# A change to a kernel

A Trainium2 kernel in raw Bass. Each change is traced through the code before it is run; then its result is given, and at the end why.

## The inputs

The reference program's inputs, by name, type and shape:

~~~text
x: float32 [32, 112, 512]
ctx_1024: float32 [32, 375, 256]
pos_1xS: int32 [1, 112]
mask_BxS_ik0: int32 [32, 112]
L0_xattn_W_mem: float32 [512, 256]
L0_xattn_W_gate: float32 [512, 1024]
L0_xattn_b_gate: float32 [512]
L0_xattn_norm_w: float32 [512]
L1_xattn_ln_in_w: float32 [512]
L1_xattn_ln_post_attn_w: float32 [512]
L1_xattn_ln_post_cross_w: float32 [512]
L1_xattn_v_qkv: float32 [512, 1536]
L1_xattn_l_qkv: float32 [512, 1536]
L1_xattn_v_dense: float32 [512, 512]
L1_xattn_l_dense: float32 [512, 512]
L1_xattn_cq_w: float32 [512, 256]
L1_xattn_ckv_w: float32 [256, 512]
L1_xattn_cdense_w: float32 [256, 512]
L1_xattn_v_gate: float32 [512, 1376]
L1_xattn_v_up: float32 [512, 1376]
L1_xattn_v_down: float32 [1376, 512]
L1_xattn_l_gate: float32 [512, 1376]
L1_xattn_l_up: float32 [512, 1376]
L1_xattn_l_down: float32 [1376, 512]
~~~

## The kernel

This version passes the check below. Parts that the changes do not touch are left out, as marked.

~~~python
from contextlib import ExitStack
import concourse.bass as bass
from concourse import mybir
F32 = mybir.dt.float32
F32R = mybir.dt.float32r
BF16 = mybir.dt.bfloat16
I32 = mybir.dt.int32
ALU = mybir.AluOpType
ACT = mybir.ActivationFunctionType
AX_X = mybir.AxisListType.X
P = 128
BATCHES, SEQ, DIM = 32, 112, 512
CTX, CDIM = 375, 256
NB = 4
GROUPS = BATCHES // NB
NT = NB * SEQ
KT = DIM // P
CT = CDIM // P
HEADS, HD = 16, 32
CHD = 16
QUADS = HEADS // 4
KC, NKC = 125, 3
CPAD = NB * CTX + 4
CEVEN = CTX + 1
# ... lines 25 to 30 left out
TILES = BATCHES * SEQ // TILE + 1
TB = TILE // P
TOKENS = BATCHES * SEQ
ID, COS, SIN = DIM, DIM + 4, DIM + 36
ROW = DIM + 68
SLOT_CONSTS = 52
RING = 8
# ... lines 38 to 57 left out
        self.sem, self.base = sem, base
# ... lines 59 to 62 left out
        self.sem, self.count = sem, 0
# ... lines 64 to 66 left out
    def now(self):
        return self.sem, self.count
def split_products(pe, out, w_hi, w_lo, x_hi, x_lo, start, stop):
    first = pe.matmul(out, w_hi, x_hi, start=start, stop=False)
    pe.matmul(out, w_hi, x_lo, start=False, stop=False)
    return first, pe.matmul(out, w_lo, x_hi, start=False, stop=stop)
def build_xattn(nc, x_t, mem_t, mem_n, mem_e, weights, e_weights, q_weights, w_gate_mem, w_mem, b_gate,
                norms, norm0_row, pos, rope_tables, identity_in, causal_in, head_masks, head_rows, mask_rows,
                slot_consts, before_in, rows, qkv, ctx_rows, h_rows, cq_rows, cd_rows, out_rows):
    with ExitStack() as ctx:
        def sb(name, shape, dt=F32):
            return ctx.enter_context(nc.sbuf_tensor(name, shape, dt))
        def sem(name):
            return ctx.enter_context(nc.semaphore(name))
        ps = ctx.enter_context(nc.psum_tensor("ps", [P, 8, 512], F32))
# ... lines 82 to 92 left out
        def rv(at, shape, parts=P):
            return part(r_arena, at, shape, parts)
        def fv(at, shape, parts=P):
            return part(f_arena, at, shape, parts)
        def both(at, shape):
            n = 1
            for s in shape:
                n *= s
            return rv(at, shape), rv(at + n, shape)
        w_raw = fv(0, (RING, 512))
        w_hi, w_lo = both(0, (RING, 512))
        ident, ident_b = sb("ident", [P, P]), sb("ident_b", [P, P], BF16)
        causal = sb("causal", [SEQ, NB, SEQ], BF16)
        norm_w, norm0 = sb("norm_w", [P, 4, KT]), sb("norm0", [P, DIM])
        gate_b, half_b = sb("gate_b", [P, KT]), sb("half_b", [P, KT])
        cmask, hmask, minus_half = sb("cmask", [P, 2]), sb("hmask", [P, QUADS]), sb("minus_half", [P, NB])
# ... lines 109 to 111 left out
        cos_sin = sb("cos_sin", [SEQ, 64])
# ... lines 113 to 120 left out
        def low(engine, out, source, high):
            return engine.tensor_tensor(out, source, high.bitcast(F32), ALU.subtract)
        w_loaded = [sem(f"w_loaded{i}") for i in range(RING)]
        w_hi_made, w_lo_made, product = sem("w_hi_made"), sem("w_lo_made"), sem("product")
        def ring_load(sp, m, row):
            if m >= RING:
                sp.wait_ge(w_lo_made, m - RING + 1)
            sp.dma_start(w_raw[:, m % RING, :], row).then_inc(w_loaded[m % RING], 16)
        def chunk_at(base, c):
            return weights[bass.ds(base + c, 1)].rearrange("o p f -> (o p) f")
        def ring_high(act, m):
            if m >= M_END:
                return
            act.wait_ge(w_loaded[m % RING], 16 * (m // RING + 1))
            if m >= RING + A_CHUNKS:
                act.wait_ge(product, m - RING - A_CHUNKS + 1)
            elif m >= RING:
                act.wait_ge(a_gate, KT * GROUPS)
            act.copy(w_hi[:, m % RING, :], w_raw[:, m % RING, :]).then_inc(w_hi_made, 1)
        def ring_low(pool, m):
# ... lines 141 to 143 left out
            low(pool, w_lo[:, m % RING, :], w_raw[:, m % RING, :], w_hi[:, m % RING, :]).then_inc(w_lo_made, 1)
        def ring_chunk(pe, m):
            pe.wait_ge(w_lo_made, m + 1)
            return w_hi[:, m % RING, :], w_lo[:, m % RING, :]
        a_gate = sem("a_gate")
# ... lines 149 to 158 stand in the diff
        pos_i, row_i = fv(17000, (SEQ,), SEQ).bitcast(I32), fv(17112, (SEQ,), SEQ).bitcast(I32)
        pos_f, pos_neg, row_f = (fv(at, (SEQ,), SEQ) for at in (17224, 17336, 17448))
        causal_raw = fv(17560, (NB, SEQ), SEQ)
        mask_sb = fv(18008, (2, BATCHES), SEQ).bitcast(I32)
# ... lines 163 to 186 stand in the diff
            for m in range(RING):
                ring_low(pool, m)
            pool.wait_ge(slots_made, 1)
            for n in range(TB):
                slot = bass.IndirectOffsetOnAxis(pad_slot[:, n:n + 1], 0)
                pool.indirect_dma_start(rows_flat, slot, tok[:, n, :], None).then_inc(pads_scattered, 16)
# ... lines 193 to 222 stand in the diff
            pe.wait_ge(tot_made, 1)
# ... lines 224 to 285 stand in the diff
        a_pt, a_pt_made, a_am, a_am_hi, a_am_lo = (sem(n) for n in ("a_pt", "a_pt_made", "a_am", "a_am_hi", "a_am_lo"))
        a_mc, a_mc_made, a_tanh, a_fused = (sem(n) for n in ("a_mc", "a_mc_made", "a_tanh", "a_fused"))
        a_turned, a_squared, a_mean, a_powered = sem("a_turned"), sem("a_squared"), sem("a_mean"), sem("a_powered")
        a_named, a_tok, a_scattered = sem("a_named"), sem("a_tok"), sem("a_scattered")
# ... lines 290 to 295 stand in the diff
        l_hi, l_lo = both(23424, (KT, NT))
        def turn_bank(b):
            return (6, 7, 4, 5)[b]
        def mc_bank(t):
            return (2, 3, 0, 1)[t]
# ... lines 301 to 317 stand in the diff
            load_x(1)
            for g in range(1, GROUPS):
                load_memory_t(g)
# ... lines 321 to 325 left out
        def a_pool(pool):
            for g in range(GROUPS + 1):
                if g:
                    for half in range(2):
                        b = slice(2 * half, 2 * half + 2)
                        pool.wait_ge(a_mean, 2 * (g - 1) + half + 1)
                        pool.tensor_tensor(a_rstd[:, b], a_ss[:, b], minus_half[0:SEQ, b], ALU.pow).then_inc(a_powered, 1)
                    for b in range(NB):
                        n = NB * (g - 1) + b
                        pool.wait_ge(a_tok, n + 1)
                        pool.indirect_dma_start(rows_flat, bass.IndirectOffsetOnAxis(slot_all[:, n:n + 1], 0),
                                                tok[0:SEQ, b, :], None).then_inc(a_scattered, 16)
        def a_act(act):
            def x_high(g):
                act.wait_ge(a_x_loaded, 16 * (g + 1))
                if g >= 2:
                    act.wait_ge(a_gate, KT * (g - 1))
# ... lines 343 to 372 stand in the diff
                        if t >= 2:
                            act.wait_ge(a_fused, KT * (g - 1) + t - 1)
                        act.activation(gate_t[:, t % 2, :], ps[:, 6 + t % 2, 0:NT], ACT.Tanh,
                                       bias=half_b[:, t:t + 1], scale=0.5).then_inc(a_tanh, 1)
                    if t in (0, 3) and g + 1 < GROUPS:
                        memory_high(g + 1, t // 3)
                if g < GROUPS:
                    for b in range(NB):
                        act.wait_ge(a_am, NB * g + b + 1)
                        act.copy(l_hi[:, CT:2 * CT, batch(b)], ps[:, b % 2, 0:CT * SEQ].rearrange(
                            "p (t s) -> p t s", t=CT)).then_inc(a_am_hi, 1)
                if g:
                    if g >= 2:
                        act.wait_ge(a_scattered, 16 * NB * (g - 1))
                    else:
                        act.wait_ge(pads_scattered, 16 * 3 * TB)
                    for b in range(NB):
                        act.wait_ge(a_turned, NB * (g - 1) + b + 1)
                        act.activation(tok[0:SEQ, b, 0:DIM], ps[0:SEQ, turn_bank(b), :], ACT.Square,
                                       scale=float(DIM) ** -0.5, accum_out=a_ss[:, b:b + 1]).then_inc(a_squared, 1)
                        if b == 1 and g + 1 < GROUPS:
                            x_high(g + 1)
                elif GROUPS > 1:
                    x_high(1)
                if g < GROUPS:
                    for t in range(KT):
# ... lines 399 to 401 left out
                        act.copy(mc[:, t, :], ps[:, mc_bank(t), 0:NT]).then_inc(a_mc_made, 1)
                if g + 1 < GROUPS:
                    u_high(g + 1)
        def a_pe(pe):
            def u(g):
                x_hi, x_lo = x_parts[g % 2]
                if g >= 2:
                    pe.wait_ge(a_tok, NB * (g - 2) + 2)
                for t in range(CT):
                    whi, wlo = ring_chunk(pe, C_U + t)
                    for k in range(KT):
                        pe.wait_ge(a_x_lo, KT * g + k + 1)
                        w = slice(k * P, (k + 1) * P)
                        _, last = split_products(pe, ps[:, 6 + t, 0:NT], whi[:, w], wlo[:, w], x_hi[:, k, :],
                                                 x_lo[:, k, :], k == 0, k == KT - 1)
# ... lines 417 to 426 stand in the diff
                    for b in range(NB):
                        m = slice(b * CTX, b * CTX + CEVEN)
                        _, last = split_products(pe, ps[0:SEQ, b, 0:CEVEN], l_hi[:, t, batch(b)], l_lo[:, t, batch(b)],
                                                 m_hi[:, t, m], m_lo[:, t, m], t == 0, t == CT - 1)
                        if t == CT - 1:
                            last.then_inc(a_s0, 1)
# ... lines 433 to 441 stand in the diff
                    for k in range(CT):
                        split_products(pe, out, wc_hi[:, k, w], wc_lo[:, k, w], l_hi[:, CT + k, :], l_lo[:, CT + k, :],
                                       k == 0, False)
                    whi, wlo = ring_chunk(pe, C_GATE + t)
                    for k in range(KT):
                        w = slice(k * P, (k + 1) * P)
                        _, last = split_products(pe, out, whi[:, w], wlo[:, w], x_hi[:, k, :], x_lo[:, k, :],
# ... lines 449 to 454 stand in the diff
                for c in range(NKC):
                    last = pe.transpose(ps[0:KC, 4 + b % 2, c * SEQ:(c + 1) * SEQ], p0[:, b, c * KC:(c + 1) * KC],
                                        ident[0:SEQ, 0:SEQ])
                last.then_inc(a_pt, 1)
            def attended(g, b):
                pe.wait_ge(a_pt_made, NB * g + b + 1)
                if b >= 2:
                    pe.wait_ge(a_am_lo, NB * g + b - 1)
                for t in range(CT):
                    for c in range(NKC):
                        last = pe.matmul(ps[:, b % 2, t * SEQ:(t + 1) * SEQ], memn[:, b * NKC + c, t * P:(t + 1) * P],
                                         pt0[:, b % 2, c * SEQ:(c + 1) * SEQ], start=c == 0, stop=c == NKC - 1)
                last.then_inc(a_am, 1)
            def turn(g):
                pe.wait_ge(a_fused, KT * (g + 1))
                if g + 1 < GROUPS:
                    pe.wait_ge(a_pt_made, NB * (g + 2))
                for b in range(NB):
                    for t in range(KT):
                        last = pe.transpose(ps[0:SEQ, turn_bank(b), t * P:(t + 1) * P], fused[:, t, batch(b)], ident[:])
                    last.then_inc(a_turned, 1)
            def context(g):
                pe.wait_ge(a_am_lo, NB * (g + 1))
                for t in range(KT):
                    whi, wlo = ring_chunk(pe, C_MC + t // 2)
                    for k in range(CT):
                        at = ((t % 2) * CT + k) * P
# ... lines 482 to 500 stand in the diff
                            transposed(g, b + 2)
                if g:
                    turn(g - 1)
                if g < GROUPS:
                    context(g)
                if g + 1 < GROUPS:
                    u(g + 1)
                    s0(g + 1)
        def a_dve(dve):
            def x_low(g):
                for t in range(KT):
                    dve.wait_ge(a_x_hi, KT * g + t + 1)
                    hi, lo = x_parts[g % 2]
                    low(dve, lo[:, t, :], x_in[g % 2][:, t, :], hi[:, t, :]).then_inc(a_x_lo, 1)
            def u_low(g):
                for t in range(CT):
                    dve.wait_ge(a_u_hi, CT * g + t + 1)
                    dve.scalar_tensor_tensor(l_lo[:, t, :], ps[:, 6 + t, 0:NT], float(DIM) ** -0.5,
                                             l_hi[:, t, :].bitcast(F32), ALU.mult, ALU.subtract).then_inc(a_u_lo, 1)
            def softmax(g):
                for b in range(NB + 1):
                    if b < NB:
                        dve.wait_ge(a_s0, NB * g + b + 1)
                        dve.tensor_reduce(a_max[:, b:b + 1], ps[0:SEQ, b, 0:CTX], AX_X, ALU.max,
                                          negate=True).then_inc(a_maxed, 1)
                    if b:
                        dve.wait_ge(a_exp, NB * g + b)
                        dve.reciprocal(a_rsum[:, b - 1:b], a_sum[:, b - 1:b]).then_inc(*d_steps.up())
                        dve.wait_ge(*d_steps.now())
                        dve.tensor_scalar(p0[:, b - 1, :], p0[:, b - 1, :], a_rsum[:, b - 1:b], None,
# ... lines 531 to 543 stand in the diff
                                             ALU.add, ALU.mult).then_inc(*d_steps.up())
                    dve.wait_ge(*d_steps.now())
                    dve.scalar_tensor_tensor(fused[:, t, :], gate_t[:, t % 2, :], 0.5, x_in[g % 2][:, t, :],
                                             ALU.mult, ALU.add).then_inc(a_fused, 1)
                if g + 2 < GROUPS:
                    memory_low(g + 2, 1)
            def attended(g, b):
                dve.wait_ge(a_pt, NB * g + b + 1)
                if b >= 2:
                    dve.wait_ge(a_am, NB * g + b - 1)
                dve.tensor_copy(pt0[:, b % 2, :], ps[0:KC, 4 + b % 2, 0:NKC * SEQ]).then_inc(a_pt_made, 1)
            def attended_low(g, b):
                dve.wait_ge(a_am_hi, NB * g + b + 1)
                low(dve, l_lo[:, CT:2 * CT, batch(b)], ps[:, b % 2, 0:CT * SEQ].rearrange("p (t s) -> p t s", t=CT),
                    l_hi[:, CT:2 * CT, batch(b)]).then_inc(a_am_lo, 1)
            def means(g, half):
                b = slice(2 * half, 2 * half + 2)
                dve.wait_ge(a_squared, NB * g + 2 * half + 2)
                dve.tensor_scalar(a_ss[:, b], a_ss[:, b], EPS, None, ALU.add).then_inc(a_mean, 1)
            def names(g):
                if g:
                    dve.wait_ge(a_scattered, 16 * NB * g)
                else:
                    dve.wait_ge(pads_scattered, 16 * 3 * TB)
                    dve.tensor_copy(tok[0:SEQ, :, COS:ROW], cos_sin[:].unsqueeze(1).to_broadcast(
                        [SEQ, NB, 64])).then_inc(*d_steps.up())
                dve.tensor_copy(tok[0:SEQ, :, ID].bitcast(I32), ids_all[:, NB * g:NB * g + NB]).then_inc(a_named, 1)
            def tokens(g, half):
# ... lines 572 to 574 left out
                for b in (2 * half, 2 * half + 1):
                    dve.scalar_tensor_tensor(tok[0:SEQ, b, 0:DIM], ps[0:SEQ, turn_bank(b), :], a_rstd[:, b:b + 1],
                                             norm0[0:SEQ, :], ALU.mult, ALU.mult).then_inc(a_tok, 1)
            for t in range(CT):
                dve.memset(m_hi[:, t, NB * CTX:CPAD].bitcast(F32), 0.0).then_inc(*d_steps.up())
# ... lines 580 to 599 stand in the diff
                            attended(g, b + 2)
                if g:
                    names(g - 1)
                    means(g - 1, 0)
                    if g + 1 < GROUPS:
                        x_low(g + 1)
                    means(g - 1, 1)
# ... lines 607 to 613 stand in the diff
        b_x_loaded = [sem(f"b_x_loaded{i}") for i in range(3)]
        b_squared, b_mean, b_powered, b_normed = sem("b_squared"), sem("b_mean"), sem("b_powered"), sem("b_normed")
# ... lines 616 to 620 left out
        b_parts = [both(8192 + 4096 * i, (KT, TILE)) for i in range(2)]
# ... lines 622 to 670 left out
        def b_act(act):
# ... lines 672 to 678 left out
            def input_high(n, t):
                act.wait_ge(b_turned, KT * n + t + 1)
                act.activation(b_parts[n % 2][0][:, t, :], ps[:, b_turn_bank(n) + t, :], ACT.Copy,
                               scale=norm_w[:, 1, t:t + 1]).then_inc(b_hi, 1)
# ... lines 683 to 703 left out
        def b_pe(pe):
# ... lines 705 to 716 left out
            for n in range(TILES):
                x_hi, x_lo = b_parts[n % 2]
                for c in range(B_CHUNKS):
# ... lines 720 to 730 left out
                    for j in range(TB):
# ... lines 732 to 736 left out
                        _, last = split_products(pe, ps[:, b_bank(n, which) + j, :], x_hi[:, k, x], x_lo[:, k, x], whi, wlo,
                                                 k == 0, k == KT - 1)
                    last.then_inc(product, 1)
        def b_dve(dve):
# ... lines 741 to 748 left out
            def input_low(n):
                hi, lo = b_parts[n % 2]
                for t in range(KT):
                    dve.wait_ge(b_hi, KT * n + t + 1)
                    dve.scalar_tensor_tensor(lo[:, t, :], ps[:, b_turn_bank(n) + t, :], norm_w[:, 1, t:t + 1],
                                             hi[:, t, :].bitcast(F32),
                                             ALU.mult, ALU.subtract).then_inc(b_lo, 1)
# ... lines 756 to 831 left out
        def c_pool(pool):
# ... lines 833 to 836 left out
            for s in range(BATCHES + 2):
                if s >= 2:
                    store(s - 2)
                if 4 <= s < 4 + KT:
                    pool.wait_ge(e_w_hi_made, s - 3)
                    low(pool, e_w_lo[:, s - 4, :], e_w_raw[:, s - 4, :], e_w_hi[:, s - 4, :]).then_inc(e_w_lo_made, 1)
                if 8 <= s < 8 + CT:
                    pool.wait_ge(e_w_hi_made, s - 3)
                    low(pool, q_w_lo[:, s - 8, :], q_w_raw[:, s - 8, :], q_w_hi[:, s - 8, :]).then_inc(e_w_lo_made, 1)
                if 11 <= s < 11 + RING:
                    ring_low(pool, M_D + s - 11)
        def c_act(act):
            def queries(b):
                act.wait_ge(c_tq, b + 1)
                act.copy(c_q_t[b % 2], ps[:, 4, 0:NT].rearrange("p (t s) -> p t s", t=KT)).then_inc(c_q, 1)
                act.wait_ge(c_tk, b + 1)
                act.copy(c_k_t[b % 2], ps[:, 5, 0:NT].rearrange("p (t s) -> p t s", t=KT)).then_inc(c_k, 1)
# ... lines 854 to 1045 left out
        def d_pe(pe):
# ... lines 1047 to 1057 left out
            def dense(n, k):
# ... lines 1059 to 1063 left out
                for j in range(TB):
                    x = slice(j * P, (j + 1) * P)
                    _, last = split_products(pe, ps[:, j, :], hi[:, k, x], lo[:, k, x], whi, wlo, k == 0, k == KT - 1)
# ... lines 1067 to 1076 left out
            def queries(n):
                hi, lo = d_x_parts
                pe.wait_ge(*d_x_lo.at(KT * (n + 1)))
                for i in range(CT):
                    for j in (2 * i, 2 * i + 1):
                        x = slice(j * P, (j + 1) * P)
                        for k in range(KT):
                            w = slice((k % 2) * CDIM, (k % 2 + 1) * CDIM)
                            _, last = split_products(pe, ps[:, 4 + i, (j % 2) * CDIM:(j % 2 + 1) * CDIM], hi[:, k, x],
# ... lines 1086 to 1173 left out
        def e_pool(pool):
            def memory_low(b):
                pool.wait_ge(e_m_hi, b + 1)
                low(pool, e_m_parts[b % 2][1], e_m[b % 2], e_m_parts[b % 2][0]).then_inc(e_m_lo, 1)
# ... lines 1178 to 1190 left out
        def e_act(act):
            def memory_high(b):
                act.wait_ge(e_m_loaded[b % 2], 16 * (b // 2 + 1))
                if b >= 2:
                    act.wait_ge(e_v, b - 1)
                act.copy(e_m_parts[b % 2][0], e_m[b % 2]).then_inc(e_m_hi, 1)
# ... lines 1197 to 1246 left out
        def e_pe(pe):
            def keys(b):
                pe.wait_ge(e_m_lo, b + 1)
                hi, lo = e_m_parts[b % 2]
                for t in range(CT):
                    for k in range(CT):
                        w = slice((t * CT + k) * P, (t * CT + k + 1) * P)
                        _, last = split_products(pe, ps[:, 3 + t, 0:CEVEN], e_w_hi[:, 0, w], e_w_lo[:, 0, w],
# ... lines 1255 to 1260 left out
            def values(b):
# ... lines 1262 to 1264 left out
                for c in range(NKC):
                    m = slice(c * KC, (c + 1) * KC)
                    out = ps[0:KC, 5 + c // 2, (c % 2) * CDIM:(c % 2 + 1) * CDIM]
                    for k in range(CT):
                        w = slice(k * CDIM, (k + 1) * CDIM)
                        _, last = split_products(pe, out, hi[:, k, m], lo[:, k, m], e_w_hi[:, 1, w], e_w_lo[:, 1, w],
# ... lines 1271 to 1333 left out
            def dense(b):
                pe.wait_ge(e_c_lo, b + 1)
                for k in range(CT):
                    _, last = split_products(pe, ps[0:SEQ, 7, :], e_c_parts[0][:, k, :], e_c_parts[1][:, k, :],
# ... lines 1338 to 1374 left out
        def e_dve(dve):
# ... lines 1376 to 1394 left out
            def keys_queries_low(b):
# ... lines 1396 to 1399 left out
                for x in range(2):
                    dve.scalar_tensor_tensor(lo[:, :, x, :], ps[:, 3:5, CEVEN:CEVEN + SEQ], cmask[:, x:x + 1],
                                             hi[:, :, x, :].bitcast(F32), ALU.mult, ALU.subtract).then_inc(e_q_lo, 1)
            def values(b):
                dve.wait_ge(e_v, b + 1)
                dve.tensor_copy(e_cv[b % 3][:, 2, :, 0:CHD], ps[0:KC, 6, 0:CDIM].rearrange("p (h d) -> p h d", h=HEADS)).then_inc(
# ... lines 1406 to 1419 left out
            for s in range(BATCHES + 2):
# ... lines 1421 to 1430 left out
                if s >= 2:
                    dve.wait_ge(e_c_hi, s - 1)
                    low(dve, e_c_parts[1], ps[:, 7, 0:CT * SEQ].rearrange("p (t s) -> p t s", t=CT), e_c_parts[0]).then_inc(
# ... lines 1434 to 1513 left out
        def f_act(act):
# ... lines 1515 to 1527 left out
            def input_high(tile):
                for t in range(KT):
                    act.wait_ge(*f_turned.at(KT * tile + t + 1))
                    act.activation(fx_hi[:, t, :], ps[:, f_pair(tile, t // 2) + t % 2, :], ACT.Copy,
                                   scale=norm_w[:, 3, t:t + 1]).then_inc(f_hi_made.sem, 1)
            squares(0)
            input_high(0)
            for tile in range(TILES):
                for i in range(FT):
# ... lines 1537 to 1542 left out
                    act.copy(h_hi[:, n % 2, :], act_h[:, n % 2, :]).then_inc(f_h_hi, 1)
# ... lines 1544 to 1547 left out
        def f_pe(pe):
# ... lines 1549 to 1558 left out
            def gate_up(tile, i):
# ... lines 1560 to 1563 left out
                for up in range(2):
                    whi, wlo = ring_chunk(pe, f_glu(tile, i) + up)
                    for k in range(KT):
# ... lines 1567 to 1569 left out
                        _, last = split_products(pe, ps[:, f_pair(tile, 2 + i) + up, :], whi[:, w], wlo[:, w],
                                                 fx_hi[:, k, :], fx_lo[:, k, :], k == 0, k == KT - 1)
                    last.then_inc(product, 1)
            def project_down(tile, i):
# ... lines 1574 to 1578 left out
                for j in range(TB):
                    c = slice(j * P, (j + 1) * P)
                    _, last = split_products(pe, ps[:, j, :], h_hi[:, n % 2, c], h_lo[:, n % 2, c], whi, wlo,
# ... lines 1582 to 1596 left out
        def f_dve(dve):
# ... lines 1598 to 1605 left out
            def input_low(tile):
                for t in range(KT):
                    dve.wait_ge(*f_hi_made.at(KT * tile + t + 1))
                    dve.scalar_tensor_tensor(fx_lo[:, t, :], ps[:, f_pair(tile, t // 2) + t % 2, :], norm_w[:, 3, t:t + 1],
                                             fx_hi[:, t, :].bitcast(F32), ALU.mult, ALU.subtract).then_inc(f_lo_made.sem, 1)
# ... lines 1611 to 1622 left out
            for tile in range(TILES):
                for i in range(FT):
# ... lines 1625 to 1634 left out
                    low(dve, h_lo[:, s, :], act_h[:, s, :], h_hi[:, s, :]).then_inc(f_h_lo, 1)
# ... lines 1636 to 1640 left out
                    input_low(tile + 1)
                outputs(tile)
# ... lines 1643 to 1649 stand in the diff
            d_sp(sp)
            e_sp(sp)
            f_sp(sp)
        @block.gpsimd
        def _(pool):
# ... lines 1655 to 1662 left out
        def _(act):
# ... lines 1664 to 1667 left out
            d_act(act)
            e_act(act)
# ... lines 1670 to 1676 stand in the diff
            d_pe(pe)
            e_pe(pe)
# ... lines 1679 to 1685 stand in the diff
            d_dve(dve)
            e_dve(dve)
            f_dve(dve)
def kernel(**inputs):
# ... lines 1690 to 1704 left out
    w_mem, w_gate = w("W_mem", 0), w("W_gate", 0).T
# ... lines 1706 to 1723 left out
    weights = np.stack(chunks)
# ... lines 1725 to 1730 left out
    slot_consts = np.zeros((P, SLOT_CONSTS), np.float32)
# ... lines 1732 to 1734 left out
    before = np.zeros((SEQ, SEQ + BATCHES), np.float32)
# ... lines 1736 to 1741 left out
    after = np.triu(np.full((SEQ, SEQ), MASKED, np.float32), 1)
    causal = np.repeat(after[:, None, :], NB, 1)
    parity = np.equal.outer(np.arange(P) // CHD % 2, np.arange(2)) * float(CHD) ** -0.5
    head_rows = np.zeros((4, 2, HEADS, QUADS), np.float32)
# ... lines 1746 to 1757 left out
        "w_gate_mem": by_tile(w_gate[DIM:]),
        "w_mem": by_tile(w_mem),
# ... lines 1760 to 1784 left out
~~~

## The check

Each version is built for the chip and then run in the instruction-level simulator with its race detector on. The run must end, and the outputs must be finite and agree with the reference within bounds. A version can fail by a data race, a semaphore race, a deadlock, NaN or inf, wrong values, a read of memory that it has not written, or a refusal by the build. The simulator fills memory that was never written with NaN and refuses most reads of bytes that still belong to an earlier tile. The race detector takes semaphore waits and drains, with what follows from them, as order. Queue order serves between TensorE's matmuls and transposes, except in the row-tile case below; on another engine it does not order a compute instruction's write after an earlier compute instruction's read, whatever the distance. It also counts as data races, when nothing orders them, two engines on one PSUM bank and 32-partition quadrant, reads included; two matmuls from different row tiles of one tiling mode into one bank and quadrant; and two Pool instructions in which different Q7 cores both read or both write the same 16 partitions, the cores being counted from each operand's start partition. A wait on an engine's compute instruction covers its earlier compute instructions. Most reads of SBUF or PSUM bytes last written under another tensor's name are refused, padding included.

## Change 1, to the kernel above

~~~diff
--- before.py
+++ after.py
@@ -149,10 +149,10 @@
         const_loaded, setup_loaded = sem("const_loaded"), sem("setup_loaded")
         s_hi, s_lo, s_wc, wc_hi_made, wc_lo_made = (sem(n) for n in (
             "s_hi", "s_lo", "s_wc", "wc_hi_made", "wc_lo_made"))
-        s_pool, s_onehot, s_cs, cs_made = sem("s_pool"), sem("s_onehot"), sem("s_cs"), sem("cs_made")
+        s_pool, s_onehot, s_cs = sem("s_pool"), sem("s_onehot"), sem("s_cs")
         s_isv, s_tot, tot_made, s_rank, slots_made, pads_zeroed = (sem(n) for n in (
             "s_isv", "s_tot", "tot_made", "s_rank", "slots_made", "pads_zeroed"))
-        pads_scattered, act_ready = sem("pads_scattered"), sem("act_ready")
+        pads_scattered, act_ready, ranks_made = sem("pads_scattered"), sem("act_ready"), sem("ranks_made")
         d_steps = Steps(sem("dve_step"))
         wm_raw, wg_raw = fv(13752, (KT, CDIM)), fv(14776, (KT, DIM))
         table_sb, onehot = fv(16824, (64,), SEQ), fv(16888, (SEQ,), SEQ)
@@ -163,24 +163,19 @@
         consts, before_sb = fv(18072, (SLOT_CONSTS,)), fv(18124, (SEQ + BATCHES,), SEQ)
         ones_sb, is_pad_s, is_v_s = fv(18268, (P,), SEQ), fv(18396, (2, BATCHES), SEQ), fv(18460, (BATCHES,), SEQ)
         totals = fv(18492, (P,), BATCHES)
-        n_v, full, gap, n_less = (fv(18620 + i, (1,)) for i in range(4))
+        full, gap, n_less = (fv(18620 + i, (1,)) for i in range(3))
         tile_v, base_now = fv(18624, (TILES,)), fv(18632, (TILES,))
         rank_v, rank_l, rank_d = (fv(at, (BATCHES,), SEQ) for at in (18640, 18672, 18704))
         pad_m = fv(18736, (TB,))
-        wm_hi, wm_lo = rv(13824, (KT, CDIM)), rv(15616, (KT, CDIM))
-        wg_hi, wg_lo = both(23424, (KT, DIM))
+        wm_hi, wm_lo = rv(15872, (KT, CDIM)), rv(29056, (KT, CDIM))
+        wg_hi, wg_lo = rv(27008, (KT, DIM)), rv(13824, (KT, DIM))
         wc_hi, wc_lo = both(8192, (CT, DIM))
         tok = fv(18904, (NB, ROW))
-        loads = [(ident, identity_in), (norm_w, norms), (norm0, norm0_row), (gate_b, b_gate), (cmask, head_masks),
-                 (hmask, head_rows)]
-        setups = [(wm_raw, w_mem), (wg_raw, w_gate_mem), (table_sb, rope_tables), (causal_raw, causal_in),
-                  (pos_i, pos.broadcast_to([SEQ, SEQ])), (mask_sb, mask_rows), (consts, slot_consts),
-                  (before_sb, before_in)]
-        def setup_sp(sp):
-            for dst, src in setups:
-                sp.dma_start(dst, src).then_inc(setup_loaded, 16)
-            for dst, src in loads:
-                sp.dma_start(dst[:], src).then_inc(const_loaded, 16)
+        rank_sb, count_sb = fv(18744, (BATCHES,), SEQ), fv(18776, (1,))
+        loads = [(mask_sb, mask_rows), (consts, slot_consts), (before_sb, before_in), (table_sb, rope_tables),
+                 (pos_i, pos.broadcast_to([SEQ, SEQ])), (causal_raw, causal_in), (ident[:], identity_in),
+                 (norm_w[:], norms), (norm0[:], norm0_row), (gate_b[:], b_gate), (cmask[:], head_masks),
+                 (hmask[:], head_rows)]
         def setup_pool(pool):
             pool.memset(minus_half[:], -0.5).then_inc(s_pool, 1)
             pool.iota(row_i, pattern=[[0, SEQ]], base=0, channel_multiplier=1).then_inc(s_pool, 1)
@@ -193,30 +188,24 @@
                 pool.indirect_dma_start(ctx_flat, slot, tok[:, n, 0:DIM], None).then_inc(pads_scattered, 16)
                 pool.indirect_dma_start(cd_flat, slot, tok[:, n, 0:DIM], None).then_inc(pads_scattered, 16)
         def setup_act(act):
-            act.wait_ge(setup_loaded, 16 * len(setups))
+            for dst, src in loads:
+                act.dma_start(dst, src).then_inc(const_loaded, 16)
+        def setup_act_consts(act):
+            act.wait_ge(const_loaded, 16 * len(loads))
+            act.copy(causal[:], causal_raw).then_inc(act_ready, 1)
+            act.copy(ident_b[:], ident[:]).then_inc(act_ready, 1)
+            act.mul(half_b[:], gate_b[:], 0.5).then_inc(act_ready, 1)
+            act.wait_ge(act_ready, 3)
+        def setup_act_weights(act):
+            act.wait_ge(setup_loaded, 32)
             act.copy(wm_hi, wm_raw).then_inc(s_hi, 1)
             for k in range(KT):
                 act.copy(wg_hi[:, k, :], wg_raw[:, k, :]).then_inc(s_hi, 1)
-            act.copy(causal[:], causal_raw).then_inc(act_ready, 1)
-            act.wait_ge(const_loaded, 16 * len(loads))
-            act.copy(ident_b[:], ident[:]).then_inc(act_ready, 1)
-            act.mul(half_b[:], gate_b[:], 0.5).then_inc(act_ready, 1)
-            act.wait_ge(act_ready, 3)
         def setup_act_wc(act):
             for t in range(CT):
                 act.wait_ge(s_wc, t + 1)
-                act.copy(wc_hi[:, t, :], ps[:, t, :]).then_inc(wc_hi_made, 1)
+                act.copy(wc_hi[:, t, :], ps[:, 6 + t, :]).then_inc(wc_hi_made, 1)
         def setup_pe(pe):
-            pe.wait_ge(s_hi, KT + 1)
-            pe.wait_ge(s_lo, KT + 1)
-            for t in range(CT):
-                for k in range(KT):
-                    w = slice(t * P, (t + 1) * P)
-                    _, last = split_products(pe, ps[:, t, :], wm_hi[:, k, w], wm_lo[:, k, w],
-                                             wg_hi[:, k, :], wg_lo[:, k, :], k == 0, k == KT - 1)
-                last.then_inc(s_wc, 1)
-            pe.wait_ge(s_onehot, 1)
-            pe.matmul(ps[0:SEQ, 2, 0:64], onehot, table_sb, start=True, stop=True).then_inc(s_cs, 1)
             pe.wait_ge(s_isv, 1)
             pe.matmul(ps[0:BATCHES, 4, 0:P], is_v_s, ones_sb, start=True, stop=True).then_inc(s_tot, 1)
             pe.matmul(ps[0:SEQ, 5, 0:BATCHES], before_sb[:, 0:SEQ], is_v_s, start=True, stop=False)
@@ -224,62 +213,80 @@
             pe.matmul(ps[0:SEQ, 5, 0:BATCHES], totals[:, 0:SEQ], before_sb[0:BATCHES, SEQ:SEQ + BATCHES],
                       start=False, stop=True)
             pe.matmul(ps[:, 5, 64:65], totals, ones_sb[0:BATCHES, 0:1], start=True, stop=True).then_inc(s_rank, 1)
+            pe.wait_ge(s_onehot, 1)
+            pe.matmul(ps[0:SEQ, 4, 128:192], onehot, table_sb, start=True, stop=True).then_inc(s_cs, 1)
+        def setup_pe_wc(pe):
+            pe.wait_ge(s_hi, KT + 1)
+            pe.wait_ge(s_lo, KT + 1)
+            for t in range(CT):
+                for k in range(KT):
+                    w = slice(t * P, (t + 1) * P)
+                    _, last = split_products(pe, ps[:, 6 + t, :], wm_hi[:, k, w], wm_lo[:, k, w],
+                                             wg_hi[:, k, :], wg_lo[:, k, :], k == 0, k == KT - 1)
+                last.then_inc(s_wc, 1)
         def setup_dve(dve):
             def now(instruction):
                 instruction.then_inc(*d_steps.up())
                 dve.wait_ge(*d_steps.now())
-            dve.wait_ge(setup_loaded, 16 * len(setups))
-            dve.wait_ge(s_pool, 2)
+            dve.wait_ge(const_loaded, 16 * len(loads))
             now(dve.tensor_scalar(is_pad_s, mask_sb, 1, None, ALU.is_equal))
             now(dve.memset(ones_sb, 1.0))
             dve.tensor_tensor(is_v_s, is_pad_s[:, 0], is_pad_s[:, 1], ALU.mult).then_inc(s_isv, 1)
-            dve.wait_ge(s_hi, 1)
-            low(dve, wm_lo, wm_raw, wm_hi).then_inc(s_lo, 1)
-            for k in range(KT):
-                dve.wait_ge(s_hi, k + 2)
-                low(dve, wg_lo[:, k, :], wg_raw[:, k, :], wg_hi[:, k, :]).then_inc(s_lo, 1)
+            dve.wait_ge(s_pool, 2)
             now(dve.tensor_copy(row_f, row_i))
             now(dve.tensor_copy(pos_f, pos_i))
             now(dve.tensor_scalar(pos_neg, pos_f, 0.0, float(SEQ), ALU.is_lt, ALU.mult))
             now(dve.tensor_tensor(pos_f, pos_f, pos_neg, ALU.add))
             now(dve.tensor_scalar(pos_f, pos_f, 0.0, float(SEQ - 1), ALU.max, ALU.min))
             dve.tensor_tensor(onehot, pos_f, row_f, ALU.is_equal).then_inc(s_onehot, 1)
+        def setup_dve_total(dve):
+            dve.wait_ge(s_tot, 1)
+            dve.tensor_copy(totals, ps[0:BATCHES, 4, 0:P]).then_inc(tot_made, 1)
+        def setup_dve_ranks(dve):
+            dve.wait_ge(s_rank, 1)
+            dve.wait_ge(s_cs, 1)
+            dve.tensor_copy(rank_sb, ps[0:SEQ, 5, 0:BATCHES]).then_inc(ranks_made, 1)
+            dve.tensor_copy(count_sb, ps[:, 5, 64:65]).then_inc(ranks_made, 1)
+            dve.tensor_copy(cos_sin[:], ps[0:SEQ, 4, 128:192]).then_inc(ranks_made, 1)
+        def setup_dve_weights(dve):
+            dve.wait_ge(s_hi, 1)
+            low(dve, wm_lo, wm_raw, wm_hi).then_inc(s_lo, 1)
+            for k in range(KT):
+                dve.wait_ge(s_hi, k + 2)
+                low(dve, wg_lo[:, k, :], wg_raw[:, k, :], wg_hi[:, k, :]).then_inc(s_lo, 1)
+        def setup_dve_wc(dve):
+            for t in range(CT):
+                dve.wait_ge(wc_hi_made, t + 1)
+                low(dve, wc_lo[:, t, :], ps[:, 6 + t, :], wc_hi[:, t, :]).then_inc(wc_lo_made, 1)
         def setup_dve_slots(dve):
             def now(instruction):
                 instruction.then_inc(*d_steps.up())
                 dve.wait_ge(*d_steps.now())
-            dve.wait_ge(s_cs, 1)
-            dve.tensor_copy(cos_sin[:], ps[0:SEQ, 2, 0:64]).then_inc(cs_made, 1)
-            dve.wait_ge(s_tot, 1)
-            dve.tensor_copy(totals, ps[0:BATCHES, 4, 0:P]).then_inc(tot_made, 1)
-            for t in range(CT):
-                dve.wait_ge(wc_hi_made, t + 1)
-                low(dve, wc_lo[:, t, :], ps[:, t, :], wc_hi[:, t, :]).then_inc(wc_lo_made, 1)
-            dve.wait_ge(s_rank, 1)
-            now(dve.tensor_copy(n_v, ps[:, 5, 64:65]))
-            now(dve.tensor_scalar(tile_v, consts[:, 0:TILES], n_v, None, ALU.is_lt))
+            dve.wait_ge(ranks_made, 3)
+            now(dve.tensor_scalar(tile_v, consts[:, 0:TILES], count_sb, None, ALU.is_lt))
             for base, first, each in ((base_b, W_B, B_CHUNKS), (base_d, W_D, D_CHUNKS), (base_f, W_F, F_CHUNKS)):
                 now(dve.tensor_scalar(base_now, tile_v, -float(each), float(first + each), ALU.mult, ALU.add))
                 now(dve.tensor_copy(base[:], base_now))
             now(dve.tensor_reduce(full, tile_v, AX_X, ALU.add))
             now(dve.tensor_scalar(full, full, float(TILE), None, ALU.mult))
             ids = consts[0:SEQ, 20:20 + BATCHES]
-            now(dve.tensor_scalar(rank_v, ps[0:SEQ, 5, 0:BATCHES], 1.0, None, ALU.subtract))
-            now(dve.tensor_tensor(rank_l, ids, ps[0:SEQ, 5, 0:BATCHES], ALU.subtract))
+            now(dve.tensor_scalar(rank_v, rank_sb, 1.0, None, ALU.subtract))
+            now(dve.tensor_tensor(rank_l, ids, rank_sb, ALU.subtract))
             now(dve.tensor_scalar(rank_l, rank_l, full[0:SEQ], None, ALU.add))
             now(dve.tensor_tensor(rank_d, rank_v, rank_l, ALU.subtract))
             now(dve.tensor_tensor(rank_d, rank_d, is_v_s, ALU.mult))
             now(dve.tensor_tensor(slot_all[:], rank_d, rank_l, ALU.add))
             now(dve.tensor_copy(ids_all[:], ids))
             grid = consts[:, 8:8 + TB]
-            now(dve.tensor_tensor(gap, full, n_v, ALU.subtract))
-            now(dve.tensor_scalar(n_less, n_v, float(TOKENS), None, ALU.subtract))
+            now(dve.tensor_tensor(gap, full, count_sb, ALU.subtract))
+            now(dve.tensor_scalar(n_less, count_sb, float(TOKENS), None, ALU.subtract))
             now(dve.tensor_scalar(pad_m, grid, gap, None, ALU.is_lt))
             now(dve.tensor_scalar(pad_m, pad_m, n_less, float(TOKENS), ALU.mult, ALU.add))
             now(dve.tensor_tensor(pad_slot[:], pad_m, grid, ALU.add))
             now(dve.memset(tok, 0.0))
             dve.tensor_scalar(tok[:, :, ID].bitcast(I32), grid, float(TOKENS), None, ALU.add).then_inc(slots_made, 1)
         a_x_loaded, a_mt_loaded, a_mn_loaded = sem("a_x_loaded"), sem("a_mt_loaded"), sem("a_mn_loaded")
+        a_mt_first = [sem(f"a_mt_first{t}") for t in range(CT)]
         a_x_hi, a_x_lo, a_m_hi, a_m_lo = sem("a_x_hi"), sem("a_x_lo"), sem("a_m_hi"), sem("a_m_lo")
         a_u, a_u_hi, a_u_lo = sem("a_u"), sem("a_u_hi"), sem("a_u_lo")
         a_s0, a_maxed, a_exp, a_p0 = sem("a_s0"), sem("a_maxed"), sem("a_exp"), sem("a_p0")
@@ -290,6 +297,7 @@
         x_in = [fv(4096 + 1792 * i, (KT, NT)) for i in range(2)]
         memt, memn = fv(7680, (NB * CTX,)), fv(9180, (NB * NKC, CDIM), KC)
         p0, pt0 = fv(12252, (NB, CTX), SEQ), fv(13752, (2, NKC * SEQ), KC)
+        memt_first = [memt, fv(12252, (NB * CTX,))]
         mc, gate_t, fused = fv(14424, (KT, NT)), fv(16216, (2, NT)), fv(17112, (KT, NT))
         x_parts = [both(10240 + 3584 * i, (KT, NT)) for i in range(2)]
         m_hi, m_lo = both(17408, (CT, CPAD))
@@ -301,17 +309,19 @@
         def a_sp(sp):
             def load_memory_t(g):
                 for t in range(CT):
-                    if CT * g + t:
-                        sp.wait_ge(a_m_lo, CT * g + t)
+                    sp.wait_ge(a_m_lo, CT * g + t)
                     sp.dma_start(memt, mem_t[g][:, t, :]).then_inc(a_mt_loaded, 16)
             def load_x(g):
                 sp.dma_start(x_in[g % 2], x_t[g]).then_inc(a_x_loaded, 16)
             def load_memory_n(g):
                 sp.dma_start(memn, mem_n[g]).then_inc(a_mn_loaded, 16)
+            ring_load(sp, 0, weights[0])
             load_x(0)
-            for c in range(CT):
-                ring_load(sp, c, weights[c])
-            load_memory_t(0)
+            ring_load(sp, 1, weights[1])
+            for t in range(CT):
+                sp.dma_start(memt_first[t], mem_t[0][:, t, :]).then_inc(a_mt_first[t], 16)
+            for dst, src in ((wm_raw, w_mem), (wg_raw, w_gate_mem)):
+                sp.dma_start(dst, src).then_inc(setup_loaded, 16)
             load_memory_n(0)
             for c in range(CT, A_CHUNKS):
                 ring_load(sp, c, weights[c])
@@ -343,30 +353,35 @@
                 for t in range(KT):
                     act.copy(x_parts[g % 2][0][:, t, :], x_in[g % 2][:, t, :]).then_inc(a_x_hi, 1)
             def memory_high(g, t):
-                act.wait_ge(a_mt_loaded, 16 * (CT * g + t + 1))
                 if g:
+                    act.wait_ge(a_mt_loaded, 16 * (CT * (g - 1) + t + 1))
                     act.wait_ge(a_s0, NB * g)
-                act.copy(m_hi[:, t, 0:NB * CTX], memt).then_inc(a_m_hi, 1)
+                else:
+                    act.wait_ge(a_mt_first[t], 16)
+                act.copy(m_hi[:, t, 0:NB * CTX], memt if g else memt_first[t]).then_inc(a_m_hi, 1)
             def u_high(g):
                 for t in range(CT):
                     act.wait_ge(a_u, CT * g + t + 1)
                     act.activation(l_hi[:, t, :], ps[:, 6 + t, 0:NT], ACT.Copy,
                                    scale=float(DIM) ** -0.5).then_inc(a_u_hi, 1)
-            for m in range(CT):
-                ring_high(act, m)
+            ring_high(act, 0)
             x_high(0)
+            ring_high(act, 1)
             for t in range(CT):
                 memory_high(0, t)
-            for m in range(CT, RING):
-                ring_high(act, m)
-            setup_act_wc(act)
             u_high(0)
+            setup_act_weights(act)
+            setup_act_consts(act)
             for g in range(GROUPS + 1):
                 if g < GROUPS:
                     for b in range(NB):
                         act.wait_ge(a_maxed, NB * g + b + 1)
                         act.activation(p0[:, b, :], ps[0:SEQ, b, 0:CTX], ACT.Exp, bias=a_max[:, b:b + 1],
                                        accum_out=a_sum[:, b:b + 1]).then_inc(a_exp, 1)
+                if g == 0:
+                    for m in range(CT, RING):
+                        ring_high(act, m)
+                    setup_act_wc(act)
                 for t in range(KT):
                     if g:
                         act.wait_ge(a_gate, KT * (g - 1) + t + 1)
@@ -417,10 +432,7 @@
                     last.then_inc(a_u, 1)
             def s0(g):
                 pe.wait_ge(a_m_lo, CT * (g + 1))
-                if g == 0:
-                    pe.wait_ge(wc_lo_made, CT)
-                    pe.wait_ge(cs_made, 1)
-                else:
+                if g:
                     pe.wait_ge(a_mc_made, KT * g)
                 for t in range(CT):
                     pe.wait_ge(a_u_lo, CT * g + t + 1)
@@ -433,9 +445,14 @@
             def gate(g):
                 x_hi, x_lo = x_parts[g % 2]
                 pe.wait_ge(a_u_lo, CT * min(g + 2, GROUPS))
+                if g == 0:
+                    pe.wait_ge(wc_lo_made, CT)
                 if g == GROUPS - 1:
                     pe.wait_ge(a_tok, NB * g)
                 for t in range(KT):
+                    if t == KT - 1 and g + 1 < GROUPS:
+                        for b in range(2):
+                            transposed(g + 1, b)
                     if t >= 2:
                         pe.wait_ge(a_tanh, KT * g + t - 1)
                     out, w = ps[:, 6 + t % 2, 0:NT], slice(t * P, (t + 1) * P)
@@ -449,6 +466,10 @@
                                                  False, k == KT - 1)
                     last.then_inc(a_gate, 1)
             def transposed(g, b):
+                if g >= 2 and b == 0:
+                    pe.wait_ge(a_tok, NB * (g - 1))
+                if g == 0 and b == 0:
+                    pe.wait_ge(ranks_made, 3)
                 pe.wait_ge(a_p0, NB * g + b + 1)
                 if b >= 2:
                     pe.wait_ge(a_pt_made, NB * g + b - 1)
@@ -482,19 +503,19 @@
                         _, last = split_products(pe, ps[:, mc_bank(t), 0:NT], whi[:, at:at + P], wlo[:, at:at + P],
                                                  l_hi[:, CT + k, :], l_lo[:, CT + k, :], k == 0, k == CT - 1)
                     last.then_inc(a_mc, 1)
+            u(0)
+            setup_pe(pe)
+            s0(0)
+            setup_pe_wc(pe)
             pe.wait_ge(const_loaded, 16 * len(loads))
-            u(0)
-            s0(0)
-            pe.wait_ge(slots_made, 1)
             for g in range(GROUPS + 1):
                 if g:
                     gate(g - 1)
                 if g < GROUPS:
-                    if g >= 2:
-                        pe.wait_ge(a_tok, NB * (g - 1))
                     pe.wait_ge(a_mn_loaded, 16 * (g + 1))
-                    transposed(g, 0)
-                    transposed(g, 1)
+                    if g == 0:
+                        transposed(g, 0)
+                        transposed(g, 1)
                     for b in range(NB):
                         attended(g, b)
                         if b + 2 < NB:
@@ -531,13 +552,16 @@
                                           ALU.mult).then_inc(a_p0, 1)
             def memory_low(g, t):
                 dve.wait_ge(a_m_hi, CT * g + t + 1)
-                low(dve, m_lo[:, t, 0:NB * CTX], memt, m_hi[:, t, 0:NB * CTX]).then_inc(a_m_lo, 1)
+                low(dve, m_lo[:, t, 0:NB * CTX], memt if g else memt_first[t], m_hi[:, t, 0:NB * CTX]).then_inc(a_m_lo, 1)
             def gated(g):
                 if g:
                     dve.wait_ge(a_turned, NB * g)
                 for t in range(KT):
                     if t == 1 and g + 2 < GROUPS:
                         memory_low(g + 2, 0)
+                    if t == KT - 1 and g + 1 < GROUPS:
+                        for b in range(2):
+                            attended(g + 1, b)
                     dve.wait_ge(a_mc_made, KT * g + t + 1)
                     dve.wait_ge(a_tanh, KT * g + t + 1)
                     dve.scalar_tensor_tensor(gate_t[:, t % 2, :], gate_t[:, t % 2, :], 1.0, mc[:, t, :],
@@ -580,20 +604,22 @@
                 dve.memset(m_lo[:, t, NB * CTX:CPAD].bitcast(F32), 0.0).then_inc(*d_steps.up())
             dve.wait_ge(*d_steps.now())
             x_low(0)
+            setup_dve(dve)
             for t in range(CT):
                 memory_low(0, t)
-            setup_dve_slots(dve)
             u_low(0)
+            setup_dve_total(dve)
+            setup_dve_weights(dve)
             softmax(0)
+            setup_dve_ranks(dve)
+            setup_dve_wc(dve)
             for g in range(GROUPS + 1):
                 if g:
                     gated(g - 1)
                 else:
-                    for t in range(CT):
-                        memory_low(1, t)
+                    attended(0, 0)
+                    attended(0, 1)
                 if g < GROUPS:
-                    attended(g, 0)
-                    attended(g, 1)
                     for b in range(NB):
                         attended_low(g, b)
                         if b + 2 < NB:
@@ -607,7 +633,10 @@
                     tokens(g - 1, 0)
                     tokens(g - 1, 1)
                 else:
+                    for t in range(CT):
+                        memory_low(1, t)
                     x_low(1)
+                    setup_dve_slots(dve)
                 if g + 1 < GROUPS:
                     u_low(g + 1)
                     softmax(g + 1)
@@ -1643,7 +1672,6 @@
         block = ctx.enter_context(nc.Block())
         @block.sync
         def _(sp):
-            setup_sp(sp)
             a_sp(sp)
             b_sp(sp)
             c_sp(sp)
@@ -1670,7 +1698,6 @@
             f_act(act)
         @block.tensor
         def _(pe):
-            setup_pe(pe)
             a_pe(pe)
             b_pe(pe)
             c_pe(pe)
@@ -1679,7 +1706,6 @@
             f_pe(pe)
         @block.vector
         def _(dve):
-            setup_dve(dve)
             a_dve(dve)
             b_dve(dve)
             c_dve(dve)
~~~

### Trace

1. The diff, hunk by hunk.
- Semaphores: `cs_made` goes, `ranks_made` comes.
- Buffers: `n_v` goes; `wm_hi`, `wm_lo`, `wg_hi`, `wg_lo` move in the r arena; `rank_sb` and `count_sb` are new at 18744 and 18776; `loads` absorbs the small setups.
- ACT: it issues the const DMAs; setup is split into consts, weights and wc; wc uses banks 6 and 7.
- PE and DVE setup: split into pieces; `onehot` now goes to bank 4, columns 128:192.
- New `a_mt_first[t]`, and `memt_first` with a second buffer at f 12252, over `p0`.
- SP: the first memory loads go to `memt_first`; `load_memory_t` always waits `CT * g + t`.
- ACT `memory_high` and prologue are reordered; `ring_high` 2..7 moves behind the exps.
- PE: `transposed(g + 1, 0..1)` moves into `gate`; setup comes after `u(0)`.
- DVE: `attended(g + 1, 0..1)` moves into `gated`; `memory_low(1, t)` moves behind the attended loop; the setup pieces are interleaved.
- The sync, tensor and vector blocks drop their setup calls.

2. Does `memt_first[1]` at f 12252..13752 collide with anything? `p0` occupies the same words, and `wm_raw` starts at 13752, so there is no overlap with it. The first write of `p0` is the Exp behind `act.wait_ge(a_maxed, 1)`. DVE increments that after `memory_low(0, 1)`, and a wait on an engine's compute instruction covers its earlier compute instructions. ACT's own read precedes `a_m_hi`, which DVE waited for. The line `act.wait_ge(a_maxed, NB * g + b + 1)` closes it.

3. Is `pt0` (13752..14424) written while `wm_raw` is still being read? DVE's `low` increments `s_lo`; PE waits `s_lo` at 5 and `s_hi` at 5 in `setup_pe_wc`, then transposes and increments `a_pt`, which DVE awaits before writing `pt0`. That is ordered. `mc` over `wg_raw` follows still later through `a_mc`.

4. PSUM in the setup. Bank 4, columns 0:128, is read by `setup_dve_total`, and PE passes `pe.wait_ge(tot_made, 1)` before the onehot matmul writes bank 4. Bank 5 is read by DVE after `s_rank` and `s_cs`, the last PE writes there. Transposes reuse banks 4 and 5 behind `pe.wait_ge(ranks_made, 3)`. Banks 6 and 7 from `u(0)` are free once `s0(0)` has waited `a_u_lo` at 2, and `setup_pe_wc` comes after that. The later `start=True` at column 64 of bank 5 clears bits of a group already finished, harmless by the Trainium skill's PSUM page: only bits are cleared, not data. No conflict found.

5. Does the prologue itself finish? PE `u(0)` needs chunks 0 and 1, whose high parts ACT makes first. ACT `u_high(0)` needs `a_u`; DVE `u_low(0)` follows, then `setup_dve_total` after `s_tot`. PE's `setup_pe` waits `s_isv`, given by `setup_dve` ahead of `memory_low(0, t)`, so PE posts `s_tot` and gets `tot_made`. ACT loads weights after `u_high(0)`; DVE's `setup_dve_weights` waits `s_hi` up to 5, all before ACT's exps. ACT's exps then need `a_maxed`, which DVE gives in `softmax(0)`. After softmax, DVE waits `wc_hi_made`; ACT reaches `setup_act_wc` after ring chunks 2..7, whose loads need no wait on `w_lo_made` while m < 8. The visible prologue runs through.

6. Now the memory pipeline for g = 1, whose consumer moved. The single buffer `memt` serves both t. SP: `sp.wait_ge(a_m_lo, CT * g + t)`.
- g=1, t=0: waits 2, met by `memory_low(0, 0)` and `memory_low(0, 1)`. The DMA brings `a_mt_loaded` to 16.
- g=1, t=1: waits 3. The third increment of `a_m_lo` is `memory_low(1, 0)` and nothing else.

7. Where does ACT need the second load? In its g = 0 trip, the loop `for t in range(KT)` skips the gate part, and `if t in (0, 3) and g + 1 < GROUPS: memory_high(g + 1, t // 3)` gives:
- t=0: `memory_high(1, 0)` waits `a_mt_loaded` at 16*(2*0+0+1) = 16 and `a_s0` at 4. Both arrive, so `a_m_hi` becomes 3.
- t=3: `memory_high(1, 1)` waits `a_mt_loaded` at 32.
Only after this loop does ACT reach `act.wait_ge(a_am, NB * g + b + 1)` and the copy with `.then_inc(a_am_hi, 1)`.

8. Where does DVE now run `memory_low(1, 0)`? In the g = 0 trip: `attended(0, 0)`, `attended(0, 1)`, then `for b in range(NB): attended_low(g, b)`, and only in the `else` after that `for t in range(CT): memory_low(1, t)`. Yet `attended_low(0, 0)` begins with `dve.wait_ge(a_am_hi, 1)`. Before the change, `memory_low(1, t)` stood in the first `else`, ahead of `attended`.

9. Could any other line break the circle? `a_am_hi` is incremented at one printed place, behind the t loop of ACT. `a_m_lo` is incremented only in `memory_low`, and the calls in `gated` are for g + 2, from the g = 1 trip on. `a_mt_loaded` is incremented only in `load_memory_t`, since the first group now uses `a_mt_first`. Lines 321 to 325 of SP are left out, but the wait inside `load_memory_t(1)` applies wherever they stand. The old wait for g=1, t=1 was 3 as well, so the numbers are unchanged; only DVE's order differs. The cycle is:
- ACT holds at `a_mt_loaded` >= 32;
- SP holds at `a_m_lo` >= 3;
- DVE holds at `a_am_hi` >= 1;
- ACT must pass its first wait to give that.
ACT's queue is strict FIFO by the Trainium skill's PSUM page, and DVE's likewise, so neither engine can step past its wait. PE meanwhile finishes `attended(0, 0)` and `attended(0, 1)`, then stalls at `a_am_lo`.

10. Remaining places, briefly. `setup_dve_slots` moves behind `x_low(1)`; it reads `consts`, `rank_sb` and `count_sb`, which `fused` would overwrite in `gated(0)`. Between them, `softmax(1)` waits on `d_steps` of a later DVE instruction, which covers the reads. `wm_lo` ends at word 30080 of the r arena; the arena's size is left out, so no claim is made. `x_high(1)` over `wm_hi` and `wg_lo` comes after `a_am`, hence after PE's products.

11. Weighing: the accesses traced before the stall are ordered by printed waits. The three-engine cycle at g = 0 arises on every schedule and needs no particular timing. The run is expected to stop with ACT, SP and DVE waiting on one another, before group 0's context is computed.

Verdict before the run: it deadlocks (chance of passing: 3 in 100).

### Result

The version failed with a semaphore race.

~~~text
SemaphoreRace: SP (I-66) increments semaphore 132:a_x_loaded from 16 to 32 and is not ordered after Activation (I-5632)'s wait for it >= 16, which can be met by SP (I-53) (incremented it to 16) and also by this update: on hardware the wait may pass after either.
~~~

## Trying a fix

SP's `load_x(1)` raises `a_x_loaded` from 16 to 32 while Activation's wait for 16 in `x_high(0)` may still be pending. Before the change, the second load of `load_memory_t(0)` waited `a_m_lo`, reached through ACT after `x_high(0)`. Change 1 replaced that call with unguarded DMAs into `memt_first`, and the printed SP prologue now has no wait that follows ACT's. A repair must order `load_x(1)` after that wait: `a_x_hi` at 1 comes from the first copy behind it. The deadlock of steps 6 to 9 is a second fault, untouched by this message: `load_memory_t(1)` needs `a_m_lo` at 3 before ACT can give `a_am_hi`. Both `memory_low(1, t)` calls must precede `attended_low(0, 0)`; placing them after the two `attended` calls keeps those early.

~~~diff
--- before.py
+++ after.py
@@ -326,4 +326,5 @@
             for c in range(CT, A_CHUNKS):
                 ring_load(sp, c, weights[c])
+            sp.wait_ge(a_x_hi, 1)
             load_x(1)
             for g in range(1, GROUPS):
@@ -620,4 +621,6 @@
                     attended(0, 0)
                     attended(0, 1)
+                    for t in range(CT):
+                        memory_low(1, t)
                 if g < GROUPS:
                     for b in range(NB):
@@ -634,6 +637,4 @@
                     tokens(g - 1, 1)
                 else:
-                    for t in range(CT):
-                        memory_low(1, t)
                     x_low(1)
                     setup_dve_slots(dve)
~~~

The increment to 32 now follows ACT's first copy and therefore its wait. The first group's DMAs are issued before SP's new wait, so it closes no circle. `memory_low(1, 0)` lets SP load the second half, ACT then gives `a_m_hi` at 4, and DVE proceeds to `attended_low`. Neither early `attended` call needs that half. No count changes. The remaining risk is another fault hidden in the reordered setup or in left-out lines that relied on the removed waits. Chance of passing: 76 in 100.

The patched version passed the check.

The pass confirms both repairs together; no run tested the reorder alone, so it does not prove the deadlock of steps 6 to 9, and the patched version was not run on a chip. The patch cures the race. It gives up issuing `load_x(1)` before ACT's first copy, and the change's place for `memory_low(1, t)`. "Both `memory_low(1, t)` calls must precede `attended_low(0, 0)`" is false: while ACT's order and the single buffer `memt` stay as they are, only `memory_low(1, 0)` must. "A repair must order `load_x(1)` after that wait" is too strict: an SP wait for `a_x_loaded` at 16 before `load_x(1)` would order it after the increments that ACT's wait counted, which is safe too; that form was not run.

## Why change 1 failed

For a wait for at least a count, an increment that it did not count is safe when ordered after the wait, or after the increments that the wait counted. The removed wait had given the first order; consecutive DMA issues on SP give neither. The second rule is that a wait must not depend on an increment queued behind another wait that it feeds.

A chip could be harmed. The Trainium skill's DMA page says early completions of a second DMA in flight can fill the first one's count and reports stale data observed that way; ACT could copy an `x_in[0]` that has not fully landed. Harm in this kernel was not run.

The trace in hindsight. No step visited `a_x_loaded`. Step 9 said "the numbers are unchanged; only DVE's order differs". SP's wait for g=1, t=1 is indeed still 3, but the wait for g=0, t=1 had been removed, so SP's order differs too. Step 1 listed the new `memt_first` loads without asking what `sp.wait_ge(a_m_lo, CT * g + t)` had held back. Step 11's "ordered by printed waits" covered memory accesses only.

The deadlock of steps 6 to 9 follows from the printed code, but no run showed it: the run of change 1 reported only the race. The patched version lacks it, since `memory_low(1, 0)` now precedes `attended_low(0, 0)`.

Step 10 is also loose: `wm_hi` (15872 to 16896) lies under `x_parts[1]`'s low half (15616 to 17408), written by `x_low(1)`, not `x_high(1)`.

Step 9 also names the wrong wait for PE. In the deadlock PE would stop in `attended(0, 2)` at its first wait, `a_pt_made` >= 3, because DVE gives that count in its own `attended(0, 2)`, behind `attended_low(0, 0)`; it would not reach the `a_am_lo` wait. Step 4 counts `s_cs` among the writes to bank 5, but its matmul writes bank 4. Neither slip touches the race.

To carry over. When a change removes a wait, check each semaphore increment that the wait held back: it may have been ordered after an earlier wait for a smaller count on that semaphore, or after the increments which that wait counted, only through the removed wait.
